# A change to a kernel

A Trainium2 kernel in raw Bass. Each change is traced through the code before it is run; then its result is given, and at the end why.

## The inputs

From the reference program:

~~~python
kernel_name = 'mk_gnn_ffn_d2_gnn_r8_a59c07'
~~~

The reference program's inputs, by name, type and shape:

~~~text
x: float32 [6250, 256]
src: int32 [206250]
dst: int32 [206250]
L0_gnn_W: float32 [256, 256]
L0_gnn_b: float32 [256]
L0_gnn_gamma: float32 [256]
L0_gnn_beta: float32 [256]
L0_ffn_router_w: float32 [8, 256]
L0_ffn_w1: float32 [8, 256, 256]
L0_ffn_b1: float32 [8, 256]
L0_ffn_w2: float32 [8, 256, 256]
L0_ffn_b2: float32 [8, 256]
L1_gnn_W: float32 [256, 256]
L1_gnn_a_src: float32 [4, 64]
L1_gnn_a_dst: float32 [4, 64]
L1_gnn_bias_gat: float32 [256]
L1_gnn_W_res: float32 [256, 256]
L1_gnn_b_res: float32 [256]
L1_gnn_gamma: float32 [256]
L1_gnn_beta: float32 [256]
L1_ffn_gate_w: float32 [256, 8]
L1_ffn_gate_b: float32 [8]
L1_ffn_w1: float32 [8, 256, 1024]
L1_ffn_b1: float32 [8, 1024]
L1_ffn_w2: float32 [8, 1024, 256]
L1_ffn_b2: float32 [8, 256]
~~~

## The kernel

This version passes the check below. Parts that the changes do not touch are left out, as marked.

~~~python
from contextlib import ExitStack
import concourse.bass as bass
from concourse import mybir
ALU = mybir.AluOpType
ACT = mybir.ActivationFunctionType
AX_X = mybir.AxisListType.X
F32 = mybir.dt.float32
BF16 = mybir.dt.bfloat16
I32 = mybir.dt.int32
U32 = mybir.dt.uint32
P = 128
NODES = 6250
D = 256
KC = D // P
NB = -(-NODES // P)
TAIL = NODES - (NB - 1) * P
EDGES = 206250
T = 2
GROUP = T * P
NG = -(-EDGES // GROUP)
# ... lines 21 to 23 left out
PAD_DST = 8191
STEPS = NG + NB - 1
W = 16
SPW = W // T
NW = -(-STEPS // SPW)
STEPS4 = NW * SPW
SQ = -(-STEPS4 // P)
BANK = 512
H = 4
C = D // H
HW_ = C + 1
RW = H * HW_
RA = RW + H
WH = W * H
MASK = 3 * P + 2
LN_EPS = 1e-5
E = 8
NEG = -1.0e38
# ... lines 42 to 44 left out
class Chain:
    def __init__(self, eng, sem):
        self.eng, self.sem, self.base = eng, sem, 0
        self.i, self.per, self.k = 0, None, 0
    def begin(self, i=0, per=None):
        assert self.k == 0
        self.i, self.per, self.k = i, per, 0
    def link(self, ins):
        self.k += 1
        ins.then_inc(self.sem, 1)
        self.eng.wait_ge(self.sem, self.i * (self.per or 0) + (self.base + self.k))
# ... lines 56 to 64 left out
    def mark(self, ins):
        self.note(ins)
        return self.k
    def need(self, k):
        self.eng.wait_ge(self.sem, self.i * (self.per or 0) + (self.base + k))
# ... lines 70 to 75 left out
def at_least(eng, sem, n):
    if not isinstance(n, int) or n > 0:
        eng.wait_ge(sem, n)
def starts_of(nc, eng, g, first, count, n):
    row = g["rank_of_step"][0:1, n, bass.ds(first, count)]
    scale = (RA, 3 * H)[n]
    _, values = nc.values_load_multi_w_load_instructions(
        row, engines=[eng.engine], min_val=0, max_val=(NB - 1) * scale,
        skip_runtime_bounds_check_because="a rank of at most NB - 1, times the width of one")
    return values
def rows_of(nc, eng, g, i, count, n):
    _, values = nc.values_load_multi_w_load_instructions(
        g["block_of_rank"][0:1, n, bass.ds(i, count)], engines=[eng.engine], min_val=0, max_val=(NB - 1) * (P, D)[n],
        skip_runtime_bounds_check_because="a block number of at most NB - 1, times the width of one")
    return values
def row_of(nc, eng, g, i):
    return rows_of(nc, eng, g, i, 1, 0)[0]
def tile_at(t, i, width):
    return t[:, bass.ds(i * width, width)]
# ... lines 95 to 100 left out
def memory(nc, ctx, phase, spent=None):
    def sb(name, shape, dt=F32):
        return ctx.enter_context(nc.sbuf_tensor(f"{phase}_{name}", shape, dt))
    def ps(name, width):
        return ctx.enter_context(nc.psum_tensor(f"{phase}_{name}", [P, 512], F32))[:, 0:width]
    def sem(name):
        made = ctx.enter_context(nc.semaphore(f"{phase}_{name}"))
        if spent is not None:
            spent.append(made)
        return made
    return sb, ps, sem
def start_phase(nc, a, g):
    with ExitStack() as ctx:
# ... lines 114 to 120 stand in the diff
        pidx_i = sb("pidx_i", [P, 1], I32)
        pidx = sb("pidx", [P, 1])
        spos_i = sb("spos_i", [P, SQ], I32)
        spos = sb("spos", [P, SQ])
        nid_i = sb("nid_i", [P, NB], I32)
# ... lines 126 to 130 left out
        far = sb("far", [P, 1])
        earlier = sb("earlier", [P, P])
        step_back = sb("step_back", [P, P])
        corner = sb("corner", [P, P])
        groups_in = sb("groups_in", [P, 1])
        ends_at = sb("ends_at", [P, NB])
        groups_before = sb("groups_before", [P, 1])
        visits = sb("visits", [P, 1])
        key = sb("key", [P, 1])
        spread = sb("spread", [P, 2, NB])
        ahead_of = sb("ahead_of", [P, 2, NB])
        rank = sb("rank", [P, 1])
        begin = sb("begin", [P, 1])
        finish = sb("finish", [P, 1])
        block_group = sb("block_group", [P, 2])
        at_rank = sb("at_rank", [P, NB])
        pidx_wide = sb("pidx_wide", [P, P])
        within = sb("within", [P, SQ * P])
        blk = sb("blk", [P, SQ])
        block_at = sb("block_at", [NB, 1])
        grp = sb("grp", [P, SQ])
# ... lines 152 to 173 stand in the diff
        var = sb("var", [P, NB])
        half = sb("half", [P, NB])
        offset = sb("offset", [P, NB])
        w_in = sb("w_in", [P, KC, D])
# ... lines 178 to 186 stand in the diff
        step_ps = [ps(f"step_ps{k}", 512)[0:1, :] for k in range(2)]
        small_ps = ps("small_ps", 512)
        blk_ps = small_ps[:, 0:2 * SQ].rearrange("p (q n) -> p q n", n=2)
        groups_ps = small_ps[:, 28:29]
        below_ps = small_ps[:, 30:31]
        block_at_ps = small_ps[0:NB, 31:32]
        spread_ps = small_ps[:, 32:32 + 2 * NB].rearrange("p (n b) -> p n b", n=2)
        perm_ps = small_ps[:, 130:130 + NB]
        ends_ps = small_ps[:, 180:180 + NB]
        total_ps = small_ps[:, 230:230 + NB]
# ... lines 197 to 203 stand in the diff
        own = sem("own")
        iotas = sem("iotas")
        last_in = sem("last_in")
        pads_ready = sem("pads_ready")
        w_loaded = sem("w_loaded")
        x_in = [sem(f"x_in{k}") for k in range(SETS)]
        consts = sem("consts")
# ... lines 211 to 215 left out
        within_ready = sem("within_ready")
        blocks_counted = sem("blocks_counted")
        groups_known = sem("groups_known")
        blocks_known = sem("blocks_known")
        reach_known = sem("reach_known")
        edges_in, *deg_in = g["row_fetches"]
        deg_used = sem("deg_used")
# ... lines 223 to 226 left out
        masks_out = sem("masks_out")
        span_in = sem("span_in")
        flags_ready = sem("flags_ready")
# ... lines 230 to 233 left out
        scales_ready = sem("scales_ready")
        xn_ready = sem("xn_ready")
        xn_turned = sem("xn_turned")
# ... lines 237 to 247 stand in the diff
            return [slice(c, min(c + BANK, n)) for c in range(0, n, BANK)]
        @block.gpsimd
        def _(pool):
            nc.gpsimd.iota(pidx_i[:, :], [[1, 1]], base=0, channel_multiplier=1).then_inc(iotas, 1)
# ... lines 252 to 271 stand in the diff
            with nc.allow_non_contiguous_dma(reason="the last destination of each group"):
# ... lines 273 to 306 stand in the diff
        @block.vector
        def _(dve):
            v = nc.vector
# ... lines 310 to 320 stand in the diff
            ch.link(v.tensor_copy(iota_f[:, :], iota_i))
            v.tensor_scalar(g["upper"][:, :], iota_f[:, 0:P], pidx[:, 0:1], None, ALU.is_ge).then_inc(consts, 1)
# ... lines 323 to 330 left out
            v.tensor_scalar(g["ident"][:, :], iota_f[:, 0:P], pidx[:, 0:1], None, ALU.is_equal).then_inc(consts, 1)
# ... lines 332 to 342 left out
            ch.link(v.tensor_tensor(key[:, :], key[:, :], far[:, :], ALU.add))
            v.tensor_scalar(spread[:, 0, :], g["ident"][:, 0:NB], key[:, 0:1], None, ALU.mult)
            v.tensor_scalar(spread[:, 1, :], g["ident"][:, 0:NB], visits[:, 0:1], None, ALU.mult).then_inc(keys_ready, 1)
            v.tensor_copy(spos[:, :], spos_i[:, :])
            dve.wait_ge(keys_spread, 1)
# ... lines 348 to 389 stand in the diff
                ch.note(v.tensor_tensor(mean[:, c], stats[:, c, 1], stats[:, c, 4], ALU.add))
                ch.note(v.tensor_tensor(half[:, c], stats[:, c, 1], stats[:, c, 4], ALU.subtract))
                ch.link(v.tensor_tensor(var[:, c], stats[:, c, 2], stats[:, c, 5], ALU.add))
                ch.note(v.tensor_scalar(mean[:, c], mean[:, c], 0.5, None, ALU.mult))
                ch.link(v.scalar_tensor_tensor(half[:, c], half[:, c], 0.25, half[:, c], ALU.mult, ALU.mult))
                v.scalar_tensor_tensor(var[:, c], var[:, c], 1.0 / D, half[:, c], ALU.mult, ALU.add).then_inc(var_ready, 1)
            def set_scales(m):
                c = slice(m * SET, (m + 1) * SET)
                dve.wait_ge(root_ready, m + 1)
                ch.link(v.reciprocal(var[:, c], var[:, c]))
                v.scalar_tensor_tensor(offset[:, c], mean[:, c], -1.0, var[:, c], ALU.mult, ALU.mult).then_inc(scales_ready, 1)
            def edge_work(q):
                at_least(dve, edges_turned, 3 * (q - 1))
                ds_, nx_ = dst_s[:, q, 0:GROUP], dst_s[:, q, 1:GROUP + 1]
                v.tensor_copy(work[q % 2][:, 0, :], src_s[:, q, :])
                ch.link(v.tensor_scalar(work[q % 2][:, 1, :], ds_, blk[:, q:q + 1], None, ALU.subtract))
# ... lines 406 to 411 stand in the diff
                    v.tensor_copy(ends[:, 0, q * T:(q + 1) * T], d3[:, :, 0])
                    v.tensor_copy(ends[:, 1, q * T:(q + 1) * T], d3[:, :, P - 1])
                    v.tensor_tensor(m[:, :, 1:P], d3[:, :, 1:P], d3[:, :, 0:P - 1], ALU.not_equal)
                    v.tensor_tensor(m[:, :, P + 2:2 * P + 2], d3, d3[:, :, 0:1].broadcast_to([P, T, P]), ALU.not_equal)
                    v.tensor_tensor(m[:, :, 2 * P + 2:3 * P + 2], d3, d3[:, :, P - 1:P].broadcast_to([P, T, P]), ALU.not_equal)
                dve.drain()
                v.tensor_scalar(masks[:, :, 1:P], masks[:, :, 1:P], NEG, None, ALU.mult)
                v.tensor_scalar(masks[:, :, P + 2:3 * P + 2], masks[:, :, P + 2:3 * P + 2], NEG, None, ALU.mult).then_inc(masks_ready, 1)
            def count_set(m):
                dve.wait_ge(deg_in[m % 2], 16 * SET * (m // 2 + 1))
                for i in range(SET):
# ... lines 423 to 478 stand in the diff
            def take_root(m):
                c = slice(m * SET, (m + 1) * SET)
                act.wait_ge(var_ready, m + 1)
                s.activation(var[:, c], var[:, c], ACT.Sqrt, bias=g["eps"][:, 0:1]).then_inc(root_ready, 1)
            def keep_edges(n):
                q, arr = divmod(n, 3)
                act.wait_ge(edges_turned, n + 1)
                out = g["edges"][arr][:, q * P * T:(q + 1) * P * T].rearrange("e (s t) -> e t s", t=T)
                s.copy(out, edge_ps[:, :, :]).then_inc(edges_kept, 1)
            def norm(i):
                if i % SET == 0:
                    act.wait_ge(scales_ready, i // SET + 1)
# ... lines 491 to 493 left out
            def move(i):
                act.wait_ge(xn_turned, i + 1)
                at_least(act, rows_ready, i - 1)
# ... lines 497 to 531 stand in the diff
            pe.wait_ge(hot_ready, 1)
            pe.wait_ge(consts, 2)
# ... lines 534 to 539 left out
            pe.wait_ge(consts, 3)
# ... lines 541 to 548 left out
            t.matmul(spread_ps[:, :, :].rearrange("p n b -> p (n b)"), g["ones"][:, :],
                     spread[:, :, :].rearrange("p n b -> p (n b)"), start=True, stop=True).then_inc(keys_spread, 1)
            pe.wait_ge(within_ready, 1)
            for q in range(SQ):
# ... lines 553 to 558 stand in the diff
            def turn(i):
                pe.wait_ge(xn_ready, i + 1)
# ... lines 561 to 564 left out
            def rows(i):
# ... lines 566 to 570 left out
            def turn_edges(n):
                q, arr = divmod(n, 3)
                pe.wait_ge(work_ready, q + 1)
                at_least(pe, edges_kept, n)
# ... lines 575 to 598 stand in the diff
        v.bn_stats(stats[:, bass.ds(i * 6, 6)], xf[:, bass.ds(i * pitch, D)])
    st = stats[:, :].rearrange("p (b s) -> p b s", s=6)
    dve.drain()
# ... lines 602 to 607 left out
def flow_phase(nc, a, g):
    with ExitStack() as ctx:
        sb, ps, sem = memory(nc, ctx, "flow")
        RING = 14
# ... lines 612 to 620 left out
        index = g["edges"][0]
        rows = [sb(f"rows{k}", [P, T, 3 * D], BF16) for k in range(RING)]
# ... lines 623 to 639 left out
        xn = sb("xn", [P, D])
# ... lines 641 to 647 left out
        rest = sb("rest", [P, E])
# ... lines 649 to 666 left out
        left = sb("left", [P, NB, H])
# ... lines 668 to 686 left out
        rows_out = [sem(f"rows_out{k}") for k in range(2)]
# ... lines 688 to 723 left out
        def _(pool):
            for n in range(STEPS):
                at_least(pool, summed, n - RING + 1)
                for t in range(T):
                    nc.gpsimd.indirect_dma_start(
                        out=rows[n % RING][:, t, :], out_offset=None, in_=g["table0"][:, :],
                        in_offset=bass.IndirectOffsetOnAxis(ap=index[:, n * T + t:n * T + t + 1], axis=0)
# ... lines 731 to 734 left out
        def _(sp):
# ... lines 736 to 754 left out
            def load(n, c):
                k = (c + PER) % PER
                at = row_of(nc, sp, g, n)
                if has(n, PER):
                    sp.wait_ge(x_out[k % 2], (n - k % 2) * 8 - 16)
                sp.dma_start(x_blk[k][:, :], a["x"][bass.ds(at, P), :]).then_inc(x_loaded[k], 16)
            def store(b, c):
                k = (c + PER) % PER
                at = row_of(nc, sp, g, b)
                sp.wait_ge(rows_ready, b + 1)
                sp.dma_start(g["table1"][bass.ds(at, P), :], row[k % 2][:, :]).then_inc(rows_out[k % 2], 16)
                sp.wait_ge(res_ready, b + 1)
                sp.dma_start(g["x_mid"][bass.ds(at, P), :], x_blk[k][:, :]).then_inc(x_out[k % 2], 16)
                sp.dma_start(g["residual"][bass.ds(at, P), :], res[k % 2][:, :]).then_inc(rows_out[k % 2], 16)
# ... lines 769 to 775 left out
            for k in range(2):
                count = (NB + 1 - k) // 2
                sp.wait_ge(x_out[k], 16 * count)
                sp.wait_ge(rows_out[k], 32 * count)
        @block.vector
        def _(dve):
            v = nc.vector
            ch = Chain(dve, own)
            def onehots(w, k):
                at_least(dve, summed, (w - 1) * AHEAD)
                dst = tile_at(g["edges"][1], w, AHEAD * T).unsqueeze(2).broadcast_to([P, AHEAD * T, P])
                v.tensor_tensor(onehot[k][:, :, :], iota_ps[:, :].unsqueeze(1).broadcast_to([P, AHEAD * T, P]), dst,
                                ALU.is_equal).then_inc(onehot_ready, 1)
# ... lines 789 to 793 left out
            def prepare_weights():
                dve.wait_ge(loaded, 16 * NLOAD)
                v.tensor_scalar(down[:, :], g["iota"][:, 0:E], -1.0, float(E), ALU.mult, ALU.add)
# ... lines 797 to 800 left out
                dve.drain()
                for c in range(KC):
                    v.reduce_sum(heads[:, c, :, C:HW_], prod[:, c, :].rearrange("p (h n) -> p h n", h=H), AX_X)
                dve.drain()
# ... lines 805 to 807 left out
                dve.drain()
# ... lines 809 to 811 left out
            def norm_stats(which, src):
                v.bn_stats(stats[:, which, :], src)
                dve.drain()
# ... lines 815 to 819 left out
                ch.link(v.scalar_tensor_tensor(node[:, :], tile_at(g["acc"], n, RA)[:, 0:D], g["dinv"][:, bass.ds(n, 1)],
                                               bias[:, :], ALU.mult, ALU.add))
# ... lines 822 to 938 left out
            v.tensor_copy(iota_ps[:, :], g["iota"][:, :])
# ... lines 940 to 1128 left out
def gat_steps_phase(nc, a, g):
    with ExitStack() as ctx:
        sb, ps, sem = memory(nc, ctx, "gat_steps")
        RING = 4
# ... lines 1133 to 1137 left out
        index = g["edges"][0]
        rows = [sb(f"rows{k}", [P, W, RA]) for k in range(RING)]
        onehot = [sb(f"onehot{k}", [P, W, P]) for k in range(2)]
        onehot_t = sb("onehot_t", [P, W * P], BF16)
        drow = [sb(f"drow{k}", [P, W * P], BF16) for k in range(2)]
        mask = [sb(f"mask{k}", [WH, MASK], BF16) for k in range(2)]
        flags = [sb(f"flags{k}", [1, 4, H, W]) for k in range(2)]
# ... lines 1145 to 1168 left out
        far = [sb(f"far{n}", [P, H]) for n in range(2)]
# ... lines 1170 to 1265 left out
            def load(w, k):
                at_least(sp, max_ready, w - 1)
                for h in range(H):
                    sp.dma_start(mask[k][h * W:(h + 1) * W, :], g["masks"][bass.ds(w * W, W), :]).then_inc(flags_in[k], 16)
                sp.dma_start(flags[k][:, :, :, :].rearrange("one n h t -> one (n h t)"), g["flags"][bass.ds(w, 1), :]
                             ).then_inc(flags_in[k], 16)
                at_least(sp, onehot_t_ready, w - 1)
                sp.dma_start(drow[k][:, :], g["drow"].rearrange("s e -> (s e)")[bass.ds(w * (W * P), W * P)].partition_broadcast(P)
                             ).then_inc(flags_in[k], 16)
# ... lines 1275 to 1279 left out
            def store(k):
                at = row_of(nc, sp, g, k)
                sp.wait_ge(normed[1], k + 1)
                sp.dma_start(g["ends_x"][bass.ds(at, P), 0:D], x_new[:, :]).then_inc(stored, 16)
                sp.dma_start(g["ends_x"][bass.ds(at, P), D:2 * D], tile_at(g["acc"], k, RA)[:, 0:D]).then_inc(stored, 16)
# ... lines 1285 to 1472 left out
            v.tensor_copy(iota_ps[:, 0:P], g["iota"][:, :])
            v.tensor_copy(iota_ps[:, P:P + 1], g["pidx"][:, :])
# ... lines 1475 to 1483 left out
            ch.note(v.tensor_scalar(absent[:, :], g["dinv"][:, :], 0.9, -1.0e30, ALU.is_ge, ALU.mult))
# ... lines 1485 to 1522 left out
                acc = headed_one(tile_at(g["acc"], k, RA)[:, 0:RW])
# ... lines 1524 to 1533 left out
                src, out = ((node[:, :], node[:, :]), (x_new[:, :], tile_at(g["acc"], k, RA)[:, 0:D]))[n]
# ... lines 1535 to 1631 left out
                    ins = t.transpose(xt_ps[:, c, :], tile_at(g["acc"], k, RA)[:, c * P:(c + 1) * P], g["ident"][:, :])
# ... lines 1633 to 1678 left out
def expert_phase(nc, a, g, out):
    with ExitStack() as ctx:
        sb, ps, sem = memory(nc, ctx, "expert")
        NT = -(-CAP // P)
# ... lines 1683 to 1697 left out
        before = sb("before", [P, NB, E])
        one = sb("one", [P, NB])
# ... lines 1700 to 1704 left out
        index = sb("index", [P, NB], I32)
# ... lines 1706 to 1766 left out
            def load(e):
                k = e % 2
                at_least(sp, down_ready, (e - 1) * NT)
                sp.dma_start(w1[k][:, :, :], a["L1_ffn_w1"][e * D:(e + 1) * D, :].rearrange("(c p) f -> p c f", p=P)
                             ).then_inc(weights_in[k], 16)
                sp.dma_start(w2[k][:, :, :], a["L1_ffn_w2"][e * F:(e + 1) * F, :].rearrange("(c p) d -> p c d", p=P)
                             ).then_inc(weights_in[k], 16)
# ... lines 1774 to 1817 left out
                v.tensor_scalar(down[:, :], g["iota"][:, 0:E], -1.0, float(E), ALU.mult, ALU.add)
                v.tensor_scalar(lane[:, :], g["iota"][:, 0:E], float(PITCH), None, ALU.mult)
# ... lines 1820 to 1836 left out
                v.tensor_tensor(ahead[:, :, :], g["later"][:, :].unsqueeze(2).broadcast_to([NB, NB, E]),
                                totals[:, :].unsqueeze(1).broadcast_to([NB, NB, E]), ALU.mult).then_inc(ahead_ready, 1)
# ... lines 1839 to 1853 left out
                ch.link(v.tensor_tensor(in_cell[:, b, :], g["iota"][:, 0:CELLS].unsqueeze(1).broadcast_to([P, CHUNK, CELLS]),
                                        cell[:, 1, b].unsqueeze(2).broadcast_to([P, CHUNK, CELLS]), ALU.is_equal))
                v.tensor_tensor(at_lane[:, b, :], g["iota"][:, :].unsqueeze(1).broadcast_to([P, CHUNK, P]),
                                cell[:, 0, b].unsqueeze(2).broadcast_to([P, CHUNK, P]), ALU.is_equal)
# ... lines 1858 to 1991 left out
def program(nc, a, out):
    with ExitStack() as whole:
        def sb(name, shape, dt=F32, ctx=whole):
            return ctx.enter_context(nc.sbuf_tensor(name, shape, dt))
        g = {"table0": nc.dram_tensor("table0", [NB * P, 3 * D], BF16).ap(),
             "table1": nc.dram_tensor("table1", [NB * P, RW], F32).ap(),
             "residual": nc.dram_tensor("residual", [NB * P, D], F32).ap(),
             "x_mid": nc.dram_tensor("x_mid", [NB * P, D], F32).ap(),
             "masks": nc.dram_tensor("masks", [SQ * P * T, MASK], BF16).ap(),
             "drow": nc.dram_tensor("drow", [SQ * P, GROUP], BF16).ap(),
             "ends": nc.dram_tensor("ends", [2, 1 + SQ * P * T], F32).ap(),
             "flags": nc.dram_tensor("flags", [NW, 4 * H * W], F32).ap(),
             "ends_x": nc.dram_tensor("ends_x", [NB * P, 2 * D], F32).ap(),
             "iota": sb("iota", [P, P]), "pidx": sb("pidx", [P, 1]),
             "ident": sb("ident", [P, P]),
# ... lines 2007 to 2014 left out
            g["rank_of_step"] = sb("rank_of_step", [1, 2, SQ * P], I32, graph)
            g["block_of_rank"] = sb("block_of_rank", [1, 2, NB], I32, graph)
            g["name"] = sb("name", [P, NB], F32, graph)
            g["later"] = sb("later", [NB, NB], F32, graph)
            g["dinv"] = sb("dinv", [P, NB], F32, graph)
# ... lines 2020 to 2023 left out
                g["acc"] = sb("acc", [P, NB * RA], F32, graph)
# ... lines 2025 to 2055 left out
            aps["dst_rows"] = nc.dram_tensor("in_dst_rows", rows.shape, mybir.dt.from_np(rows.dtype), kind="ExternalInput").ap()
# ... lines 2057 to 2064 left out
~~~

## The check

Each version is built for the chip and then run in the instruction-level simulator with its race detector on. The run must end, and the outputs must be finite and agree with the reference within bounds. A version can fail by a data race, a semaphore race, a deadlock, NaN or inf, wrong values, a read of memory that it has not written, or a refusal by the build. The simulator fills memory that was never written with NaN and refuses most reads of bytes that still belong to an earlier tile.

## Change 1, to the kernel above

~~~diff
--- before.py
+++ after.py
@@ -114,7 +114,9 @@
         sb, ps, sem = memory(nc, ctx, "start", g["spent"])
         SET = 7
         SETS = NB // SET
-        EDGES_AT = (1, 3, 5)
+        EDGES_AT = (2, 4, 6)
+        LAG = 3 * SET
+        FIRST = 2
         LAST = NGP - (SQ - 1) * P
         assert SETS * SET == NB and EDGES % GROUP and 0 < LAST <= P
         iota_f = sb("iota_f", [P, SQ * P])
@@ -152,22 +154,18 @@
         grp_i = sb("grp_i", [P, SQ], I32)
         total = sb("total", [P, NB])
         upto = sb("upto", [P, NB])
-        reach = sb("reach", [P, 2, NB])
+        reach = sb("reach", [P, 2, NB + 1])
         reach_i = sb("reach_i", [P, NB], I32)
-        reach_next = sb("reach_next", [P, 2, NB])
+        rank_of_block = sb("rank_of_block", [1, NB], I32)
         hit = sb("hit", [P, SET, GROUP], BF16)
         hot = hit[:, :, :].rearrange("p s e -> p (s e)").rearrange("p (n q e) -> p n q e", n=2, e=P)
         degree = sb("degree", [P, NB])
+        dinv_n = sb("dinv_n", [P, NB])
         dinv_t = sb("dinv_t", [NB, P])
         dst_s = sb("dst_s", [P, SQ, GROUP + 1], I32)
         src_s = sb("src_s", [P, SQ, GROUP], I32)
         work = [sb(f"work{k}", [P, 3, GROUP]) for k in range(2)]
-        masks = sb("masks", [P, SQ * T, MASK], BF16)
         drow = sb("drow", [P, SQ, GROUP], BF16)
-        ends = sb("ends", [P, 2, SQ * T])
-        span = sb("span", [NW, 2, W + 2])
-        step_flags = sb("step_flags", [NW, 4, W])
-        head_flags = sb("head_flags", [NW, 4, H, W])
         zero_row = sb("zero_row", [1, 2])
         stats = sb("stats", [P, NB, 6])
         mean = sb("mean", [P, NB])
@@ -178,9 +176,15 @@
         w_t = sb("w_t", [P, KC, D])
         xn = [sb(f"xn{k}", [P, D]) for k in range(2)]
         xn_t = [w_in[:, k, :].rearrange("p (c n) -> p c n", c=KC) for k in range(2)]
-        left = xn
+        left = [sb(f"left{k}", [P, D]) for k in range(3)]
         with ExitStack() as counted:
             deg_rows = [counted.enter_context(nc.sbuf_tensor(f"start_deg_rows{k}", [P, SET, GROUP + 1], I32)) for k in range(2)]
+        masks = sb("masks", [P, SQ * T, MASK], BF16)
+        ends = sb("ends", [P, 2, SQ * T])
+        span = sb("span", [NW, 2, W + 2])
+        step_flags = sb("step_flags", [NW, 4, W])
+        head_flags = sb("head_flags", [NW, 4, H, W])
+        sb("gap", [P, 512])
         iota_i = deg_rows[0][:, :, :].rearrange("p s e -> p (s e)")[:, 0:SQ * P]
         DEEP = 6
         parts = [sb(f"parts{k}", [P, 3, D], BF16) for k in range(DEEP)]
@@ -197,7 +201,8 @@
         upto_ps = small_ps[:, 280:280 + NB]
         dinv_t_ps = small_ps[0:NB, 330:330 + P]
         dinv_ps = small_ps[:, 460:460 + NB]
-        reach_ps = small_ps[:, 32:32 + 2 * NB]
+        reach_ps = [small_ps[:, 32 + 2 * SET * m:32 + 2 * SET * (m + 1)].rearrange("p (n b) -> p n b", n=2) for m in range(SETS)]
+        rank_ps = small_ps[0:1, 180:180 + NB]
         edge_ps = ps("edge_ps", T * P).rearrange("p (t e) -> p t e", t=T)
         xt_ps = [ps(f"xt_ps{k}", 512).rearrange("p (c n) -> p c n", c=KC) for k in range(2)]
         row_ps = [ps(f"row_ps{k}", D) for k in range(2)]
@@ -237,11 +242,19 @@
         xn_t_ready = sem("xn_t_ready")
         rows_ready = sem("rows_ready")
         rows_kept = sem("rows_kept")
-        reach_ready = sem("reach_ready")
-        degrees = sem("degrees")
-        dinv_ready = sem("dinv_ready")
+        set_counted = sem("set_counted")
+        steps_ready = sem("steps_ready")
+        degree_ready = sem("degree_ready")
+        degree_rooted = sem("degree_rooted")
+        dinv_known = sem("dinv_known")
+        dinv_turned = sem("dinv_turned")
+        dinv_kept = sem("dinv_kept")
+        dinv_ranked = sem("dinv_ranked")
         high_ready = sem("high_ready")
+        left_ready = sem("left_ready")
+        mid_ready = sem("mid_ready")
         parts_ready = sem("parts_ready")
+        self_ready = sem("self_ready")
         rows_out = [sem(f"rows_out{k}") for k in range(DEEP)]
         block = ctx.enter_context(nc.Block())
         def cuts(n):
@@ -252,20 +265,36 @@
             nc.gpsimd.iota(iota_i, [[1, SQ * P]], base=0, channel_multiplier=0).then_inc(iotas, 1)
             nc.gpsimd.iota(spos_i[:, :], [[P, SQ]], base=0, channel_multiplier=1).then_inc(iotas, 1)
             nc.gpsimd.iota(nid_i[:, :], [[P, NB]], base=0, channel_multiplier=1).then_inc(iotas, 1)
+            def degree_rows(m):
+                at_least(pool, deg_used, m - 1)
+                for i in range(SET):
+                    nc.gpsimd.indirect_dma_start(
+                        out=deg_rows[m % 2][:, i, :], out_offset=None, in_=a["dst_rows"][:, :],
+                        in_offset=bass.IndirectOffsetOnAxis(ap=reach_i[:, m * SET + i:m * SET + i + 1], axis=0)
+                        ).then_inc(deg_in[m % 2], 16)
+            def own_rows(m):
+                _, at = nc.values_load_multi_w_load_instructions(
+                    rank_of_block[0:1, m * SET:(m + 1) * SET], engines=[pool.engine], min_val=0, max_val=(NB - 1) * RA,
+                    skip_runtime_bounds_check_because="a rank of at most NB - 1, times the width of one")
+                pool.wait_ge(dinv_known, m + 1)
+                for i in range(m * SET, (m + 1) * SET):
+                    pool.wait_ge(rows_kept, i + 1)
+                    nc.gpsimd.tensor_tensor(g["acc"][:, bass.ds(at[i - m * SET], D)], g["x"][:, i, :],
+                                            dinv_n[:, i:i + 1].broadcast_to([P, D]), ALU.mult).then_inc(self_ready, 1)
+            pool.wait_ge(reach_known, 1)
+            degree_rows(0)
+            degree_rows(1)
             pool.wait_ge(groups_known, 1)
             for q in range(SQ):
                 for out, arr in ((dst_s[:, q, :], a["dst_rows"]), (src_s[:, q, :], a["src"])):
                     nc.gpsimd.indirect_dma_start(
                         out=out, out_offset=None, in_=arr[:, :],
                         in_offset=bass.IndirectOffsetOnAxis(ap=grp_i[:, q:q + 1], axis=0)).then_inc(edges_in, 16)
-            pool.wait_ge(reach_known, 1)
-            for b in range(NB):
-                m, i = divmod(b, SET)
-                if i == 0:
-                    at_least(pool, deg_used, m - 1)
-                nc.gpsimd.indirect_dma_start(
-                    out=deg_rows[m % 2][:, i, :], out_offset=None, in_=a["dst_rows"][:, :],
-                    in_offset=bass.IndirectOffsetOnAxis(ap=reach_i[:, b:b + 1], axis=0)).then_inc(deg_in[m % 2], 16)
+            for m in range(2, SETS):
+                degree_rows(m)
+            pool.wait_ge(blocks_known, 1)
+            for m in range(SETS):
+                own_rows(m)
         @block.sync
         def _(sp):
             sp.wait_ge(pads_ready, 1)
@@ -273,34 +302,42 @@
                 sp.dma_start(last_i[:, 0:SQ - 1], a["dst"][0:(SQ - 1) * P, GROUP - 1:GROUP].rearrange("(q p) one -> p (q one)", p=P)
                              ).then_inc(last_in, 16)
                 sp.dma_start(last_i[0:LAST, SQ - 1:SQ], a["dst"][(SQ - 1) * P:NGP, GROUP - 1:GROUP]).then_inc(last_in, 16)
+            def load(m):
+                c = slice(m * SET, (m + 1) * SET)
+                sp.dma_start(g["x"][:, c, :], a["x"].rearrange("(b p) d -> p b d", p=P)[:, c, :]).then_inc(x_in[m], 16)
+            def store(m):
+                for i in range(m * SET, (m + 1) * SET):
+                    sp.wait_ge(parts_ready, i + 1)
+                    sp.dma_start(g["table0"][i * P:(i + 1) * P, :], parts[i % DEEP][:, :, :].rearrange("p s d -> p (s d)")
+                                 ).then_inc(rows_out[i % DEEP], 16)
+            load(0)
             sp.dma_start(w_in[:, :, :], a["L0_gnn_W"].rearrange("(o p) k -> p o k", p=P)).then_inc(w_loaded, 16)
-            sp.wait_ge(blocks_known, 1)
-            for m in range(SETS):
-                for i, at in enumerate(rows_of(nc, sp, g, m * SET, SET, 0)):
-                    sp.dma_start(g["x"][:, m * SET + i, :], a["x"][bass.ds(at, P), :]).then_inc(x_in[m], 16)
+            for m in range(1, SETS):
+                load(m)
+            sp.wait_ge(consts, 1)
             with nc.allow_non_contiguous_dma(reason="the ends of each tile"):
                 for n in range(2):
                     sp.dma_start(g["ends"][n:n + 1, 0:1], zero_row[:, 0:1]).then_inc(masks_out, 16)
+                for m in range(0, SETS - 3):
+                    store(m)
                 sp.wait_ge(masks_ready, 1)
+                for n in range(2):
+                    sp.dma_start(g["ends"][n, 1:1 + SQ * P * T].rearrange("(q p t) -> p q t", p=P, t=T),
+                                 ends[:, n, :].rearrange("p (q t) -> p q t", t=T)).then_inc(masks_out, 16)
                 sp.dma_start(g["masks"].rearrange("(q p t) c -> p q t c", p=P, t=T),
                              masks[:, :, :].rearrange("p (q t) c -> p q t c", t=T)).then_inc(masks_out, 16)
                 sp.dma_start(g["drow"].rearrange("(q p) e -> p q e", p=P), drow[:, :, :]).then_inc(masks_out, 16)
-                for n in range(2):
-                    sp.dma_start(g["ends"][n, 1:1 + SQ * P * T].rearrange("(q p t) -> p q t", p=P, t=T),
-                                 ends[:, n, :].rearrange("p (q t) -> p q t", t=T)).then_inc(masks_out, 16)
+                store(SETS - 3)
                 sp.wait_ge(masks_out, 16 * 6)
                 for n in range(2):
                     row = g["ends"][n, 0:NW * W].rearrange("(w t) -> w t", t=W)
                     sp.dma_start(span[:, n, 0:W], row).then_inc(span_in, 16)
                     tail = g["ends"][n, W:W + NW * W].rearrange("(w t) -> w t", t=W)
                     sp.dma_start(span[:, n, W:W + 2], tail[:, 0:2]).then_inc(span_in, 16)
+            store(SETS - 2)
             sp.wait_ge(flags_ready, 1)
             sp.dma_start(g["flags"][:, :], head_flags[:, :, :, :].rearrange("w n h t -> w (n h t)")).then_inc(masks_out, 16)
-            for m in range(SETS):
-                for i, at in enumerate(rows_of(nc, sp, g, m * SET, SET, 0), m * SET):
-                    sp.wait_ge(parts_ready, i + 1)
-                    sp.dma_start(g["table0"][bass.ds(at, P), :], parts[i % DEEP][:, :, :].rearrange("p s d -> p (s d)")
-                                 ).then_inc(rows_out[i % DEEP], 16)
+            store(SETS - 1)
             for k in range(DEEP):
                 sp.wait_ge(rows_out[k], 16 * len(range(k, NB, DEEP)))
             sp.wait_ge(masks_out, 16 * 7)
@@ -310,11 +347,9 @@
             ch = Chain(dve, own)
             v.memset(last_i[:, SQ - 1:SQ], PAD_DST).then_inc(pads_ready, 1)
             v.memset(zero_row[:, :], 0.0)
-            v.memset(masks[:, :, 0:1], NEG)
-            v.memset(masks[:, :, P:P + 2], NEG)
             v.memset(g["ones"][:, :], 1.0)
             v.memset(ones_b[:, :], 1.0)
-            v.memset(reach_next[:, :, :], 0.0)
+            v.memset(reach[:, :, 0:1], 0.0)
             v.memset(g["eps"][:, :], LN_EPS).then_inc(consts, 1)
             dve.wait_ge(iotas, 4)
             ch.link(v.tensor_copy(pidx[:, :], pidx_i[:, :]))
@@ -348,42 +383,48 @@
             v.tensor_copy(upto[:, :], upto_ps[:, :])
             v.tensor_copy(total[:, :], total_ps[:, :])
             ch.link(v.tensor_tensor(groups_before[:, :], below_ps[:, :], groups_in[:, :], ALU.subtract))
-            ch.link(v.tensor_scalar(ahead_of[:, 0, :], spread_ps[:, 0, :], key[:, 0:1], None, ALU.is_lt))
-            ch.link(v.tensor_tensor(ahead_of[:, 1, :], spread_ps[:, 1, :], ahead_of[:, 0, :], ALU.mult))
-            v.reduce_sum(rank[:, :], ahead_of[:, 0, :], AX_X)
-            ch.link(v.reduce_sum(begin[:, :], ahead_of[:, 1, :], AX_X))
-            ch.link(v.tensor_tensor(begin[:, :], begin[:, :], far[:, :], ALU.add))
-            ch.link(v.tensor_tensor(finish[:, :], begin[:, :], visits[:, :], ALU.add))
-            ch.link(v.tensor_scalar(within[:, :], iota_f[:, :], begin[:, 0:1], None, ALU.is_ge))
-            v.tensor_copy(block_group[:, 0:1], pidx[:, :])
-            v.tensor_tensor(block_group[:, 1:2], groups_before[:, :], begin[:, :], ALU.subtract)
-            v.tensor_scalar(at_rank[:, :], iota_f[:, 0:NB], rank[:, 0:1], None, ALU.is_equal)
-            ch.link(v.scalar_tensor_tensor(within[:, :], iota_f[:, :], finish[:, 0:1], within[:, :], ALU.is_lt, ALU.mult))
-            dve.sem_inc(within_ready, 1)
-            ch.link(v.tensor_tensor_scan(reach[:, 0, :], total[:, :], total[:, :], 0.0, ALU.add, ALU.bypass))
-            ch.link(v.tensor_tensor(reach[:, 0, :], reach[:, 0, :], total[:, :], ALU.subtract))
-            ch.link(v.tensor_tensor(reach[:, 0, :], reach[:, 0, :], upto[:, :], ALU.add))
-            dve.wait_ge(blocks_counted, 1)
-            v.tensor_copy(block_at[:, :], block_at_ps[:, :])
-            ch.link(v.tensor_tensor(grp[:, :], spos[:, :], blk_ps[:, :, 1], ALU.add))
-            v.tensor_scalar(grp_i[:, :], grp[:, :], float(NG), None, ALU.min).then_inc(groups_known, 1)
-            for n, scale in enumerate((P, D)):
-                ins = v.tensor_scalar(g["block_of_rank"][:, n, :], perm_ps[0:1, :], float(scale), None, ALU.mult)
-            ins.then_inc(blocks_known, 1)
-            v.tensor_copy(reach_i[:, :], reach[:, 0, :]).then_inc(reach_known, 1)
-            v.tensor_scalar(g["name"][:, :], perm_ps[:, :], float(P), pidx[:, 0:1], ALU.mult, ALU.add)
-            v.tensor_scalar(g["later"][:, :], perm_ps[0:NB, :], block_at[:, 0:1], None, ALU.is_gt)
-            ch.link(v.tensor_scalar(blk[:, :], blk_ps[:, :, 0], float(P), None, ALU.mult))
-            for k, c in enumerate(cuts(SQ * P)):
-                for n, scale in enumerate((RA, 3 * H)):
-                    v.tensor_scalar(g["rank_of_step"][:, n, c], step_ps[k][:, 0:c.stop - c.start], float(scale), None, ALU.mult)
-            v.tensor_copy(g["iota"][:, :], iota_f[:, 0:P])
-            v.tensor_copy(g["pidx"][:, :], pidx[:, :])
-            v.tensor_tensor(step_back[:, :], g["ident"][:, :], earlier[:, :], ALU.subtract)
-            v.tensor_scalar(corner[:, :], corner[:, :], -1.0, None, ALU.mult)
+            up_to = reach[:, 0, 1:NB + 1]
+            ch.link(v.tensor_tensor_scan(up_to, total[:, :], total[:, :], 0.0, ALU.add, ALU.bypass))
+            ch.link(v.tensor_tensor(up_to, up_to, total[:, :], ALU.subtract))
+            ch.link(v.tensor_tensor(up_to, up_to, upto[:, :], ALU.add))
+            v.tensor_copy(reach_i[:, :], up_to).then_inc(reach_known, 1)
+            def ranks():
+                ch.link(v.tensor_scalar(ahead_of[:, 0, :], spread_ps[:, 0, :], key[:, 0:1], None, ALU.is_lt))
+                ch.link(v.tensor_tensor(ahead_of[:, 1, :], spread_ps[:, 1, :], ahead_of[:, 0, :], ALU.mult))
+                v.reduce_sum(rank[:, :], ahead_of[:, 0, :], AX_X)
+                ch.link(v.reduce_sum(begin[:, :], ahead_of[:, 1, :], AX_X))
+                ch.link(v.tensor_tensor(begin[:, :], begin[:, :], far[:, :], ALU.add))
+                ch.link(v.tensor_tensor(finish[:, :], begin[:, :], visits[:, :], ALU.add))
+                ch.link(v.tensor_scalar(within[:, :], iota_f[:, :], begin[:, 0:1], None, ALU.is_ge))
+                v.tensor_copy(block_group[:, 0:1], pidx[:, :])
+                v.tensor_tensor(block_group[:, 1:2], groups_before[:, :], begin[:, :], ALU.subtract)
+                v.tensor_scalar(at_rank[:, :], iota_f[:, 0:NB], rank[:, 0:1], None, ALU.is_equal)
+                ch.link(v.scalar_tensor_tensor(within[:, :], iota_f[:, :], finish[:, 0:1], within[:, :], ALU.is_lt, ALU.mult))
+                dve.sem_inc(within_ready, 1)
+            def places():
+                dve.wait_ge(blocks_counted, 1)
+                ch.link(v.tensor_tensor(grp[:, :], spos[:, :], blk_ps[:, :, 1], ALU.add))
+                v.tensor_scalar(grp_i[:, :], grp[:, :], float(NG), None, ALU.min).then_inc(groups_known, 1)
+                v.tensor_scalar(blk[:, :], blk_ps[:, :, 0], float(P), None, ALU.mult)
+                v.tensor_tensor(step_back[:, :], g["ident"][:, :], earlier[:, :], ALU.subtract)
+                v.tensor_scalar(corner[:, :], corner[:, :], -1.0, None, ALU.mult)
+                v.tensor_scalar(rank_of_block[:, :], rank_ps[:, :], float(RA), None, ALU.mult).then_inc(blocks_known, 1)
+            def orders():
+                v.tensor_copy(block_at[:, :], block_at_ps[:, :])
+                for n, scale in enumerate((P, D)):
+                    v.tensor_scalar(g["block_of_rank"][:, n, :], perm_ps[0:1, :], float(scale), None, ALU.mult)
+                v.tensor_scalar(g["name"][:, :], perm_ps[:, :], float(P), pidx[:, 0:1], ALU.mult, ALU.add)
+                dve.drain()
+                v.tensor_scalar(g["later"][:, :], perm_ps[0:NB, :], block_at[:, 0:1], None, ALU.is_gt)
+            def step_ranks():
+                for k, c in enumerate(cuts(SQ * P)):
+                    for n, scale in enumerate((RA, 3 * H)):
+                        v.tensor_scalar(g["rank_of_step"][:, n, c], step_ps[k][:, 0:c.stop - c.start], float(scale), None, ALU.mult)
+                v.tensor_copy(g["iota"][:, :], iota_f[:, 0:P])
+                v.tensor_copy(g["pidx"][:, :], pidx[:, :])
             def set_stats(m):
                 c = slice(m * SET, (m + 1) * SET)
-                dve.wait_ge(x_in[m], 16 * SET)
+                dve.wait_ge(x_in[m], 16)
                 for b in range(m * SET, (m + 1) * SET):
                     v.bn_stats(stats[:, b, :], g["x"][:, b, :])
                 dve.drain()
@@ -406,6 +447,8 @@
                 v.tensor_tensor(work[q % 2][:, 2, :], ds_, nx_, ALU.not_equal).then_inc(work_ready, 1)
                 v.tensor_scalar(drow[:, q, :], work[q % 2][:, 1, :], -1.0, float(P), ALU.max, ALU.min)
             def tile_masks():
+                v.memset(masks[:, :, 0:1], NEG)
+                v.memset(masks[:, :, P:P + 2], NEG)
                 for q in range(SQ):
                     d3 = dst_s[:, q, 0:GROUP].rearrange("p (t e) -> p t e", t=T)
                     m = masks[:, q * T:(q + 1) * T, :]
@@ -423,56 +466,86 @@
                     b = m * SET + i
                     v.tensor_scalar(hit[:, i, :], deg_rows[m % 2][:, i, 0:GROUP], nid[:, b:b + 1], None, ALU.is_le)
                 dve.drain().then_inc(deg_used, 1)
-                ch.link(v.reduce_sum(reach[:, 1, m * SET:(m + 1) * SET], hit[:, :, :], AX_X))
-            def split(i):
-                k = i % 2
+                v.reduce_sum(reach[:, 1, 1 + m * SET:1 + (m + 1) * SET], hit[:, :, :], AX_X).then_inc(set_counted, 1)
+            def degrees(m):
+                c = slice(m * SET, (m + 1) * SET)
+                dve.wait_ge(steps_ready, m + 1)
+                ch.link(v.tensor_scalar(degree[:, c], reach_ps[m][:, 0, :], float(GROUP), 1.0, ALU.mult, ALU.add))
+                v.tensor_tensor(degree[:, c], degree[:, c], reach_ps[m][:, 1, :], ALU.add).then_inc(degree_ready, 1)
+            def inverse(m):
+                c = slice(m * SET, (m + 1) * SET)
+                dve.wait_ge(degree_rooted, m + 1)
+                v.reciprocal(dinv_n[:, c], degree[:, c]).then_inc(dinv_known, 1)
+            def rest(i):
+                k = i % 3
                 dve.wait_ge(high_ready, i + 1)
-                ch.link(v.tensor_tensor(left[k][:, :], tile_at(g["acc"], i, RA)[:, 0:D], parts[i % DEEP][:, 0, :], ALU.subtract))
-                ch.link(v.tensor_copy(parts[i % DEEP][:, 1, :], left[k][:, :]))
-                v.tensor_tensor(parts[i % DEEP][:, 2, :], left[k][:, :], parts[i % DEEP][:, 1, :], ALU.subtract).then_inc(parts_ready, 1)
+                at_least(dve, parts_ready, i - 2)
+                v.scalar_tensor_tensor(left[k][:, :], g["x"][:, i, :], dinv_n[:, i:i + 1], parts[i % DEEP][:, 0, :], ALU.mult,
+                                       ALU.subtract).then_inc(left_ready, 1)
+            def low(i):
+                dve.wait_ge(left_ready, i + 1)
+                dve.wait_ge(mid_ready, i + 1)
+                v.tensor_tensor(parts[i % DEEP][:, 2, :], left[i % 3][:, :], parts[i % DEEP][:, 1, :], ALU.subtract
+                                ).then_inc(parts_ready, 1)
+            def split(m):
+                for i in range(m * SET, (m + 1) * SET):
+                    if i == 0:
+                        dve.wait_ge(dinv_known, m + 1)
+                    rest(i)
+                    if i:
+                        low(i - 1)
+            def flags():
+                dve.wait_ge(span_in, 64)
+                head, tail = span[:, 0, :], span[:, 1, :]
+                jump, fwd, bwd, wide = (step_flags[:, n, :] for n in range(4))
+                n1 = ch.mark(v.tensor_tensor(jump, head[:, 1:W + 1], tail[:, 0:W], ALU.not_equal))
+                n2 = ch.mark(v.tensor_tensor(wide, head[:, 1:W + 1], tail[:, 1:W + 1], ALU.not_equal))
+                ch.need(n1)
+                n1 = ch.mark(v.memset(step_flags[0:1, 0, 0:1], 1.0))
+                ch.need(n2)
+                n2 = ch.mark(v.tensor_tensor(fwd[:, 1:W], jump[:, 1:W], wide[:, 0:W - 1], ALU.max))
+                n3 = ch.mark(v.tensor_tensor(bwd[:, 0:W - 1], jump[:, 1:W], wide[:, 1:W], ALU.max))
+                n4 = ch.mark(v.memset(fwd[:, 0:1], 1.0))
+                n5 = ch.mark(v.memset(bwd[:, W - 1:W], 1.0))
+                ch.need(n5)
+                v.tensor_scalar(head_flags[:, :, :, :], step_flags[:, :, :].unsqueeze(2).broadcast_to([NW, 4, H, W]), NEG, None,
+                                ALU.mult).then_inc(flags_ready, 1)
             set_stats(0)
+            ranks()
+            set_scales(0)
             set_stats(1)
-            set_scales(0)
+            places()
             set_scales(1)
-            dve.wait_ge(edges_in, 32 * SQ)
-            for q in range(SQ):
-                edge_work(q)
-                if q + 2 < SETS:
-                    set_stats(q + 2)
-                if q == SQ - 1:
+            for m in range(SETS + 3):
+                if 0 < m < SETS - 1:
+                    set_scales(m + 1)
+                if 0 <= m - 2 < SETS:
+                    inverse(m - 2)
+                if m + 2 < SETS:
+                    set_stats(m + 2)
+                if m == FIRST:
+                    dve.wait_ge(edges_in, 32 * SQ)
+                if 0 <= m - FIRST < SQ:
+                    edge_work(m - FIRST)
+                if m == SETS:
                     tile_masks()
-                if q:
-                    count_set(q - 1)
-                if 0 < q < SETS - 1:
-                    set_scales(q + 1)
-            count_set(SETS - 1)
-            v.tensor_copy(reach_next[:, :, 1:NB], reach[:, :, 0:NB - 1]).then_inc(reach_ready, 1)
-            dve.wait_ge(degrees, 1)
-            ch.link(v.tensor_scalar(degree[:, :], reach_ps[:, 0:NB], float(GROUP), 1.0, ALU.mult, ALU.add))
-            v.tensor_tensor(degree[:, :], degree[:, :], reach_ps[:, NB:2 * NB], ALU.add).then_inc(degrees, 1)
-            dve.wait_ge(degrees, 3)
-            v.reciprocal(degree[:, :], degree[:, :]).then_inc(degrees, 1)
-            dve.wait_ge(degrees, 5)
-            v.tensor_copy(dinv_t[:, :], dinv_t_ps[:, :]).then_inc(degrees, 1)
-            dve.wait_ge(degrees, 7)
-            v.tensor_copy(g["dinv"][:, :], dinv_ps[:, :]).then_inc(dinv_ready, 1)
-            dve.wait_ge(span_in, 64)
-            head, tail = span[:, 0, :], span[:, 1, :]
-            jump, fwd, bwd, wide = (step_flags[:, n, :] for n in range(4))
-            n1 = ch.mark(v.tensor_tensor(jump, head[:, 1:W + 1], tail[:, 0:W], ALU.not_equal))
-            n2 = ch.mark(v.tensor_tensor(wide, head[:, 1:W + 1], tail[:, 1:W + 1], ALU.not_equal))
-            ch.need(n1)
-            n1 = ch.mark(v.memset(step_flags[0:1, 0, 0:1], 1.0))
-            ch.need(n2)
-            n2 = ch.mark(v.tensor_tensor(fwd[:, 1:W], jump[:, 1:W], wide[:, 0:W - 1], ALU.max))
-            n3 = ch.mark(v.tensor_tensor(bwd[:, 0:W - 1], jump[:, 1:W], wide[:, 1:W], ALU.max))
-            n4 = ch.mark(v.memset(fwd[:, 0:1], 1.0))
-            n5 = ch.mark(v.memset(bwd[:, W - 1:W], 1.0))
-            ch.need(n5)
-            v.tensor_scalar(head_flags[:, :, :, :], step_flags[:, :, :].unsqueeze(2).broadcast_to([NW, 4, H, W]), NEG, None,
-                            ALU.mult).then_inc(flags_ready, 1)
-            for i in range(NB):
-                split(i)
+                if 0 <= m - 3 < SETS:
+                    split(m - 3)
+                if m == SETS + 1:
+                    flags()
+                if 0 <= m - 1 < SETS:
+                    degrees(m - 1)
+                if m == 0:
+                    orders()
+                if m < SETS:
+                    count_set(m)
+                if m == 0:
+                    step_ranks()
+            low(NB - 1)
+            dve.wait_ge(dinv_turned, 1)
+            v.tensor_copy(dinv_t[:, :], dinv_t_ps[:, :]).then_inc(dinv_kept, 1)
+            dve.wait_ge(dinv_ranked, 1)
+            v.tensor_copy(g["dinv"][:, :], dinv_ps[:, :])
         @block.scalar
         def _(act):
             s = nc.scalar
@@ -497,35 +570,43 @@
                 s.copy(xn_t[i % 2][:, :, :], xt_ps[i % 2][:, :, 0:P]).then_inc(xn_t_ready, 1)
             def keep(i):
                 act.wait_ge(rows_ready, i + 1)
-                s.copy(tile_at(g["acc"], i, RA)[:, 0:D], row_ps[i % 2][:, :]).then_inc(rows_kept, 1)
-            def scaled(i):
+                s.copy(g["x"][:, i, :], row_ps[i % 2][:, :]).then_inc(rows_kept, 1)
+            def degree_root(m):
+                c = slice(m * SET, (m + 1) * SET)
+                act.wait_ge(degree_ready, m + 1)
+                s.activation(degree[:, c], degree[:, c], ACT.Sqrt).then_inc(degree_rooted, 1)
+            def high(i):
+                if i % SET == 0:
+                    act.wait_ge(dinv_known, i // SET + 1)
+                act.wait_ge(rows_kept, i + 1)
                 at_least(act, rows_out[i % DEEP], 16 * (i // DEEP))
-                rows = tile_at(g["acc"], i, RA)[:, 0:D]
-                s.activation(parts[i % DEEP][:, 0, :], rows, ACT.Copy, scale=g["dinv"][:, i:i + 1])
-                s.activation(rows, rows, ACT.Copy, scale=g["dinv"][:, i:i + 1]).then_inc(high_ready, 1)
+                s.activation(parts[i % DEEP][:, 0, :], g["x"][:, i, :], ACT.Copy, scale=dinv_n[:, i:i + 1]).then_inc(high_ready, 1)
+            def middle(i):
+                act.wait_ge(left_ready, i + 1)
+                s.copy(parts[i % DEEP][:, 1, :], left[i % 3][:, :]).then_inc(mid_ready, 1)
             act.wait_ge(w_turned, 1)
             s.copy(w_t[:, :, :], xt_ps[0][:, :, :]).then_inc(w_ready, 1)
             take_root(0)
             take_root(1)
             act.wait_ge(w_ready, 1)
-            for i in range(NB + 2):
+            for i in range(NB + LAG + 1):
                 m, at = divmod(i, SET)
                 if at == 0 and 0 < m < SETS - 1:
                     take_root(m + 1)
+                if at == 0 and 0 <= m - 2 < SETS:
+                    degree_root(m - 2)
                 if i < NB:
                     norm(i)
                 if 0 <= i - 1 < NB:
                     move(i - 1)
-                if 0 <= i - 2:
+                if 0 <= i - 2 < NB:
                     keep(i - 2)
-                if at in EDGES_AT and m < SQ:
-                    keep_edges(3 * m + EDGES_AT.index(at))
-            act.wait_ge(degrees, 2)
-            s.activation(degree[:, :], degree[:, :], ACT.Sqrt).then_inc(degrees, 1)
-            act.wait_ge(dinv_ready, 1)
-            act.wait_ge(rows_kept, NB)
-            for i in range(NB):
-                scaled(i)
+                if 0 <= i - LAG < NB:
+                    high(i - LAG)
+                if 0 <= i - LAG - 1 < NB:
+                    middle(i - LAG - 1)
+                if at in EDGES_AT and 0 <= m - FIRST < SQ:
+                    keep_edges(3 * (m - FIRST) + EDGES_AT.index(at))
         @block.tensor
         def _(pe):
             t = nc.tensor
@@ -553,6 +634,7 @@
                 t.matmul(blk_ps[:, q, :], within[:, q * P:(q + 1) * P], block_group[:, :], start=True, stop=True)
             t.matmul(perm_ps[:, :], pidx_wide[:, :], at_rank[:, :], start=True, stop=True)
             t.matmul(block_at_ps[:, :], at_rank[:, :], pidx[:, :], start=True, stop=True)
+            t.matmul(rank_ps[:, :], rank[:, 0:1], g["ident"][:, 0:NB], start=True, stop=True)
             for k, c in enumerate(cuts(SQ * P)):
                 ins = t.matmul(step_ps[k][:, 0:c.stop - c.start], rank[:, 0:1], within[:, c], start=True, stop=True)
             ins.then_inc(blocks_counted, 1)
@@ -575,24 +657,28 @@
                 for tt in range(T):
                     ins = t.transpose(edge_ps[:, tt, :], work[q % 2][:, arr, tt * P:(tt + 1) * P], g["ident"][:, :])
                 ins.then_inc(edges_turned, 1)
+            def steps(m):
+                pe.wait_ge(set_counted, m + 1)
+                for n in range(2):
+                    t.matmul(reach_ps[m][:, n, :], step_back[:, :], reach[:, n, 1 + m * SET:1 + (m + 1) * SET], start=True, stop=False)
+                    ins = t.matmul(reach_ps[m][:, n, :], corner[:, :], reach[:, n, m * SET:(m + 1) * SET], start=False, stop=True)
+                ins.then_inc(steps_ready, 1)
             pe.wait_ge(w_ready, 1)
             assert SQ == SETS
-            for i in range(NB + 1):
+            for i in range(NB + LAG):
                 if i < NB:
                     turn(i)
-                if i:
+                if 0 <= i - 1 < NB:
                     rows(i - 1)
                 m, at = divmod(i, SET)
-                if at in EDGES_AT and m < SQ:
-                    turn_edges(3 * m + EDGES_AT.index(at))
-            pe.wait_ge(reach_ready, 1)
-            reach_flat, next_flat = (r[:, :, :].rearrange("p n b -> p (n b)") for r in (reach, reach_next))
-            t.matmul(reach_ps[:, :], step_back[:, :], reach_flat, start=True, stop=False)
-            t.matmul(reach_ps[:, :], corner[:, :], next_flat, start=False, stop=True).then_inc(degrees, 1)
-            pe.wait_ge(degrees, 4)
-            t.matmul(dinv_t_ps[:, :], degree[:, :], g["ident"][:, :], start=True, stop=True).then_inc(degrees, 1)
-            pe.wait_ge(degrees, 6)
-            t.matmul(dinv_ps[:, :], dinv_t[:, :], at_rank[0:NB, :], start=True, stop=True).then_inc(degrees, 1)
+                if at == SET - 1 and 0 <= m - 1 < SETS:
+                    steps(m - 1)
+                if at in EDGES_AT and 0 <= m - FIRST < SQ:
+                    turn_edges(3 * (m - FIRST) + EDGES_AT.index(at))
+            pe.wait_ge(dinv_known, SETS)
+            t.matmul(dinv_t_ps[:, :], dinv_n[:, :], g["ident"][:, :], start=True, stop=True).then_inc(dinv_turned, 1)
+            pe.wait_ge(dinv_kept, 1)
+            t.matmul(dinv_ps[:, :], dinv_t[:, :], at_rank[0:NB, :], start=True, stop=True).then_inc(dinv_ranked, 1)
 def emit_stats(nc, dve, ch, xf, pitch, stats, mean, var, half, var_ready):
     v = nc.vector
     with dve.Fori(0, NB) as i:
~~~

### Trace

1. Hunks in order.
- Constants: `EDGES_AT = (2, 4, 6)`, `LAG = 3 * SET` = 21, `FIRST = 2`.
- Buffers: `reach` becomes [P, 2, 50], `reach_next` goes, `rank_of_block` and `dinv_n` are new, and `left` becomes three tiles. `masks`, `ends`, `span`, `step_flags`, `head_flags` and a `gap` now follow the closed `counted` stack.
- PSUM: `reach_ps` is seven slices of `small_ps`; `rank_ps` takes columns 180 to 228.
- Semaphores: `degrees`, `reach_ready` and `dinv_ready` go; new ones include `set_counted`, `steps_ready`, `degree_ready`, `dinv_known`, `left_ready` and `mid_ready`.
- Pool: degree rows are fetched early; `own_rows` multiplies into `g["acc"]`.
- SP: x is loaded in node order, stores are interleaved, and the `masks`, `drow` and `ends` transfers are reordered.
- DVE: helpers and a ten-trip loop. ACT and PE: loops extended by LAG.

2. Constants: NB = 49, NG = 806, STEPS = 854, NW = 107, STEPS4 = 856, SQ = 7, SETS = 7. The `SQ == SETS` assertion holds.

3. Does the overlay of `masks` on `deg_rows` keep `parts` clear? `deg_rows` takes 2·7·257·4 = 14392 B. The new tiles take 14·386·2 = 10808, then 112, 144, 256, 1024 and 2048, which is 14392 B. `parts` therefore starts at or past the end of `deg_rows`. The mask memsets moved into `tile_masks`, at m = 7, after `count_set(6)` and its drain, and all degree fetches have been waited for by then. `iota_i`, also an alias, is copied out before `reach_known`. The overlay closes. Space: the mask group saves about 12.3 KB by overlaying, against 9.2 KB for `parts` and 3 KB for `left`. Growth is small and the whole total cannot be formed.

4. Is `small_ps` written by PE while DVE reads it? `steps(0)` waits `set_counted` 1, raised by `count_set(0)`, which DVE issues after `orders()`. `steps(1)` needs `set_counted` 2, and `degrees(0)` precedes `count_set(1)` in trip 1. In the last case `degrees(6)` is in trip 7 and `inverse(6)` in trip 8; only then does `dinv_known` reach 7 for the PE write of `dinv_t_ps`. `dinv_kept` and `dinv_ranked` order the rest. The slices span 32 to 129, below `perm_ps` at 130. `rank_ps` is written after `within_ready`, when the prefix reads are over. The two accumulation groups in `steps` run one after the other, so a new start, which the Trainium skill's PSUM page says clears bits over the bank, interrupts no open sum.

5. Does the shifted `reach` equal the old pair? The memset clears column 0 for both n, and `reach[:, n, m*SET:(m+1)*SET]` is the predecessor column. `steps(m)` reads columns 7m to 7m+7; `count_set(m+1)` writes from 7m+8. Disjoint.

6. Pool: is `own_rows` legal and fed? All its operands are SBUF. `rank_of_block` is written with `blocks_known`, which pool waits for. The largest start is 48·264 = 12672, and 12672 + 256 ≤ 12936. `dinv_known` and `rows_kept` order both inputs, and x row i is not rewritten after `keep(i)`. The allocation of `g["x"]` is left out. `degree_rows(m)` waits `deg_used` m−1, so its slot is free.

7. The splitting pipeline: `rest(i)` waits `high_ready` i+1, and ACT raised that after `dinv_known`, `rows_kept` and `rows_out`. The reuse of `left[i % 3]` waits `parts_ready` i−2, so `low(i-3)` has finished, and that waited for `middle(i-3)`. `parts` slots are freed by `rows_out` at 16·(i//6). Closed.

8. Does the loop deadlock? Trip 1 needs `root_ready` 3 from ACT i = 7 and `steps_ready` 1 from PE i = 13; both use only scales 0 and 1, made before the loop. Trip 3: `split(0)` needs `high(0..6)` at ACT 21 to 27; those trips need scales 3 and `work_ready` 2, and `edge_work(1)` precedes `split(0)`. Trip 8: `high(41)` needs store 35, behind the span loads, which wait only for `masks_out` 96. `flags()` follows `split(5)`, which contains `low(34)`, the last part of `store(4)`. Last: `high(48)` needs store 42, behind `flags_ready`, raised in trip 8. No cycle. `masks_out` counts 2 + 2 + 1 + 1 transfers to 96, then 112.

9. What does `masks_ready` cover now? SP does:
`sp.wait_ge(masks_ready, 1)`
then `ends`, `masks`, and
`sp.dma_start(g["drow"].rearrange("(q p) e -> p q e", p=P), drow[:, :, :])`.
All seven q slices of `drow` are read. The writer is in `edge_work(q)`: `v.tensor_scalar(drow[:, q, :], work[q % 2][:, 1, :], ...)`. The loop has `if 0 <= m - FIRST < SQ: edge_work(m - FIRST)`, so with FIRST = 2, q = 0 is trip 2, q = 5 is trip 7 and q = 6 is trip 8. But `if m == SETS: tile_masks()` runs in trip 7, and its last instruction raises `masks_ready`. The old code ran `tile_masks()` when `q == SQ - 1`, after `edge_work(6)`. Now one `edge_work` remains.

10. Could another wait hold SP back until `edge_work(6)`? Before `masks_ready`, SP runs `store(0)` to `store(3)`, up to part 27. `low(27)` is issued at the first item of `split(4)`, still in trip 7. The other waits before the `drow` transfer, on `pads_ready` and `consts`, do not need `edge_work(6)`. In the reverse direction, `split(4)` needs `high(34)`, which waits `rows_out[4]` at 80, hence store 28, which SP issues in `store(4)` after the `drow` transfer. So `edge_work(6)` always comes after that transfer was issued, and no DVE wait on `masks_out` orders its completion before the write. The write of `drow[:, 6, :]` and the DMA read of those bytes are unordered.

11. Which report comes first? The transfer copies 128 rows of 256 bf16 values that nothing in this phase has written, so NaN fill goes to DRAM; then DVE writes the same SBUF bytes with no semaphore from the transfer. The Trainium skill's DMA page tells the author to wait for the completion semaphore before relying on a transfer, and here nobody on DVE waits for it. A refusal of the unwritten read is the near alternative. `masks` and `ends` depend only on `dst_s`, complete since `edges_in` 224, so they are unaffected.

12. Weighing: the buffers, PSUM slices and pipeline close; the one fault is on every schedule. `masks_ready` is raised a trip before the last slice of `drow` is produced, and the transfer and `edge_work(6)` touch the same SBUF bytes unordered. The forecast is a data race on `drow`, with an unwritten read as the second possibility.

Verdict before the run: it fails with a data race (chance of passing: 5 in 100).

### Result

The version read memory that it had not written, or went out of bounds.

~~~text
RuntimeError: Attempt to read data for sbuf tensor start_drow (id: 70) accessed memory that's partially uninitialized
~~~

## Trying a fix

Steps 9 and 10 found this fault. The unwritten bytes of `start_drow` are `drow[:, 6, :]`, as step 11's near alternative had it. `FIRST = 2` set it off; with the `drow` transfer right behind `masks_ready`, `edge_work(6)` must precede `tile_masks()`, which cannot wait until trip 8 because `split(4)` needs store 28.

~~~diff
--- before.py
+++ after.py
@@ -117,5 +117,5 @@
         EDGES_AT = (2, 4, 6)
         LAG = 3 * SET
-        FIRST = 2
+        FIRST = 1
         LAST = NGP - (SQ - 1) * P
         assert SETS * SET == NB and EDGES % GROUP and 0 < LAST <= P
~~~

`edge_work(6)` moves to trip 7, ahead of `tile_masks()`, whose drain and `masks_ready` then cover every slice of `drow`. PE and ACT shift with the same constant. `edge_work(6)` needs `edges_turned` 15, given by PE at i = 41, whose ACT side needs only stores through 12. Edge fetches follow two ungated degree sets, so trip 1 can wait for them. The remaining risk is a fault that the early stop hid. Chance of passing: 84 in 100.

The patched version passed the check.

The pass confirms that raising `masks_ready` after `edge_work(6)` cures the fault; the patched version was not run on a chip. It adds no wait, and gives up the second trip of delay before edge work: DVE now waits for `edges_in` in trip 1. The forecast's "only stores through 12" is short: `turn(41)` waits for `xn_ready` 42, which likely follows `high(19)`, hence store 13. That still precedes `masks_ready`.

## Why change 1 failed

The deciding rule comes from the code: a producer must precede the signal that releases its reader. Before the change, `tile_masks()` ran at `q == SQ - 1`, after `edge_work(q)`, so its semaphore covered the last slice. A chip would be harmed (not run): stale SBUF bytes could go to `g["drow"]`, which `gat_steps_phase` loads.

The trace in hindsight. Steps 9 and 10 found the place and the order; step 11 went wrong by ranking. Its placing of the refusal as "the near alternative", and step 12's forecast of "a data race on `drow`", do not follow from step 10, which had shown that `edge_work(6)` "always comes after that transfer was issued".

Step 10's last sentence, that the DMA read and the write of `drow[:, 6, :]` "are unordered", is false as well, and steps 11 and 12 build on it. SP issues store 28 on the same queue after the `drow` transfer. Both have 128 partitions outermost, which the Trainium skill's DMA page spreads over 16 engines. Within one ring a later packet's write, here store 28's semaphore increment, comes after an earlier packet's read. `high(34)` waits for all 16 of those increments, and `edge_work(6)` follows `split(4)`, which waits for `high(34)`. The read is therefore over before the write, without any wait on `masks_out`, and the fault is only that the read comes first.

Step 11 assumed that NaN fill would be copied to DRAM and the run go on to the write. The check as stated fails "a read of memory that it has not written", so that sentence and the printed code were enough to put the unwritten read first.

Other counts recomputed hold: 14392 B on both sides of the overlay, store 35 for `high(41)`, store 42 for `high(48)`. The trace named no second fault, and the patched version showed none in the check.

To carry over. When a loop's producer is shifted by an offset such as `FIRST`, recount which trip writes the last slice against the trip that raises the semaphore covering the whole buffer. If the reader is forced ahead of the only writer, forecast the unwritten read rather than the race.
